# A change to a kernel

A Trainium2 kernel in raw Bass. Each change is traced through the code before it is run; then its result is given, and at the end why.

## The reference

~~~python
import numpy as np
import jax
import jax.numpy as jnp
def _softmax(x, axis=-1):
    return jax.nn.softmax(x, axis=axis)
def _gelu(x):
    return jax.nn.gelu(x, approximate=True)
def _silu(x):
    return jax.nn.silu(x)
def _sigmoid(x):
    return jax.nn.sigmoid(x)
def _layernorm(x, axis=-1, eps=1e-05):
    m = jnp.mean(x, axis=axis, keepdims=True)
    v = jnp.var(x, axis=axis, keepdims=True)
    return (x - m) / jnp.sqrt(v + eps)
def _scatter_add(tgt, idx, src, axis=0):
    return tgt.at[idx].add(src)
def _segment_sum(src, seg, n):
    return jax.ops.segment_sum(src, seg, n)
kernel_name = 'mk_seq_postln_d1_jaxref_r4_cf2db9'
def setup_inputs(seed: int=0):
    np.random.seed(seed)
    _w = jnp.asarray
    def _L0_attn_setup():
        import jax, jax.numpy as jnp
        import numpy as np
        B, L, D, H = (4, 256, 256, 16)
        HD = D // H
        MAX_LEN = 256
        SCALE = HD ** 0.5
        def _rel_idx(seq_len):
            r = jnp.arange(seq_len)
            dist = r[None, :] - r[:, None]
            return jnp.clip(dist, -MAX_LEN, MAX_LEN) + MAX_LEN
        key = jax.random.key(seed)
        ks = jax.random.split(key, 7)
        sd = 1.0 / np.sqrt(D)
        x = jax.random.normal(ks[0], (B, L, D), dtype=jnp.float32)
        Wq = jax.random.normal(ks[1], (D, D), dtype=jnp.float32) * sd
        Wk = jax.random.normal(ks[2], (D, D), dtype=jnp.float32) * sd
        Wv = jax.random.normal(ks[3], (D, D), dtype=jnp.float32) * sd
        Wo = jax.random.normal(ks[4], (D, D), dtype=jnp.float32) * sd
        pek = jax.random.normal(ks[5], (2 * MAX_LEN + 1, HD), dtype=jnp.float32) / np.sqrt(HD)
        pev = jax.random.normal(ks[6], (2 * MAX_LEN + 1, HD), dtype=jnp.float32) / np.sqrt(HD)
        return {'x': x, 'Wq': Wq, 'Wk': Wk, 'Wv': Wv, 'Wo': Wo, 'pek': pek, 'pev': pev}
    _L0_attn_in = _L0_attn_setup()
    def _L0_ffn_setup():
        import jax, jax.numpy as jnp
        import numpy as np
        DIM = 256
        HIDDEN = 768
        SCALE = 1.0 / 127.0
        def _dequant(w_int, dtype):
            return w_int.astype(dtype) * jnp.asarray(SCALE, dtype)
        key = jax.random.key(seed)
        k_x, k_g, k_u, k_d = jax.random.split(key, 4)
        x = jax.random.normal(k_x, (4, 512, DIM), dtype=jnp.float32)
        w_gate = jax.random.randint(k_g, (HIDDEN, DIM), -127, 128, dtype=jnp.int32)
        w_up = jax.random.randint(k_u, (HIDDEN, DIM), -127, 128, dtype=jnp.int32)
        w_down = jax.random.randint(k_d, (DIM, HIDDEN), -127, 128, dtype=jnp.int32)
        return {'x': x, 'w_gate': w_gate, 'w_up': w_up, 'w_down': w_down}
    _L0_ffn_in = _L0_ffn_setup()
    _d = {'L0_attn_x': _L0_attn_in['x'], 'L0_attn_Wq': _L0_attn_in['Wq'], 'L0_attn_Wk': _L0_attn_in['Wk'], 'L0_attn_Wv': _L0_attn_in['Wv'], 'L0_attn_Wo': _L0_attn_in['Wo'], 'L0_attn_pek': _L0_attn_in['pek'], 'L0_attn_pev': _L0_attn_in['pev'], 'L0_ffn_w_gate': _L0_ffn_in['w_gate'], 'L0_ffn_w_up': _L0_ffn_in['w_up'], 'L0_ffn_w_down': _L0_ffn_in['w_down']}
    _x0 = _d['L0_attn_x']
    _d['L0_attn_x'] = jax.random.normal(jax.random.fold_in(jax.random.key(seed), 1), (16, 1024, 256), dtype=_x0.dtype)
    del _x0
    return _d
def reference(L0_attn_x, L0_attn_Wq, L0_attn_Wk, L0_attn_Wv, L0_attn_Wo, L0_attn_pek, L0_attn_pev, L0_ffn_w_gate, L0_ffn_w_up, L0_ffn_w_down):
    def _L0_attn_ref(x, Wq, Wk, Wv, Wo, pek, pev):
        import jax, jax.numpy as jnp
        import numpy as np
        B, L, D, H = (4, 256, 256, 16)
        HD = D // H
        MAX_LEN = 256
        SCALE = HD ** 0.5
        def _rel_idx(seq_len):
            r = jnp.arange(seq_len)
            dist = r[None, :] - r[:, None]
            return jnp.clip(dist, -MAX_LEN, MAX_LEN) + MAX_LEN
        b, s, _ = x.shape
        def proj(W):
            return (x @ W.T).reshape(b, s, H, HD).transpose(0, 2, 1, 3)
        Q, K, V = (proj(Wq), proj(Wk), proj(Wv))
        scores = jnp.einsum('bhqd,bhkd->bhqk', Q, K) / SCALE
        idx = _rel_idx(s)
        rel_k = pek[idx]
        scores = scores + jnp.einsum('bhqd,qkd->bhqk', Q, rel_k) / SCALE
        causal = jnp.tril(jnp.ones((s, s), dtype=bool))
        scores = jnp.where(causal[None, None], scores, -jnp.inf)
        attn = jax.nn.softmax(scores, axis=-1)
        out = jnp.einsum('bhqk,bhkd->bhqd', attn, V)
        rel_v = pev[idx]
        out = out + jnp.einsum('bhqk,qkd->bhqd', attn, rel_v)
        out = out.transpose(0, 2, 1, 3).reshape(b, s, D)
        return out @ Wo.T
    def _L0_ffn_ref(x, w_gate, w_up, w_down):
        import jax, jax.numpy as jnp
        import numpy as np
        DIM = 256
        HIDDEN = 768
        SCALE = 1.0 / 127.0
        def _dequant(w_int, dtype):
            return w_int.astype(dtype) * jnp.asarray(SCALE, dtype)
        wg = _dequant(w_gate, x.dtype)
        wu = _dequant(w_up, x.dtype)
        wd = _dequant(w_down, x.dtype)
        gate = jnp.einsum('bsd,hd->bsh', x, wg)
        up = jnp.einsum('bsd,hd->bsh', x, wu)
        h = jax.nn.silu(gate) * up
        return jnp.einsum('bsh,dh->bsd', h, wd)
    x = L0_attn_x
    x = _layernorm(x + _L0_attn_ref(x, L0_attn_Wq, L0_attn_Wk, L0_attn_Wv, L0_attn_Wo, L0_attn_pek, L0_attn_pev), axis=-1)
    x = _layernorm(x + _L0_ffn_ref(x, L0_ffn_w_gate, L0_ffn_w_up, L0_ffn_w_down), axis=-1)
    return x
_drawn_inputs = setup_inputs
def setup_inputs(seed=0):
    import zlib
    import numpy as np
    out = dict(_drawn_inputs(seed))
    spreads = {}
    factors = {}
    for name, (base, spread) in spreads.items():
        noise = np.random.default_rng([zlib.crc32(name.encode()), seed]).standard_normal(out[name].shape)
        drawn = base * np.exp(spread * noise) if base else spread * noise
        out[name] = jnp.asarray(drawn.astype(out[name].dtype))
    for name, factor in factors.items():
        out[name] = (out[name] * factor).astype(out[name].dtype)
    return out
~~~

## The kernel

This version passes the check below. Parts that the changes do not touch are left out, as marked.

~~~python
from contextlib import ExitStack
import concourse.bass as bass
from concourse import mybir
ALU = mybir.AluOpType
ACT = mybir.ActivationFunctionType
F32 = mybir.dt.float32
BF16 = mybir.dt.bfloat16
I32 = mybir.dt.int32
AX = mybir.AxisListType
P = 128
HD = 16
MAXD = 256
GRP = 4
# ... lines 14 to 18 left out
ROWS = HD * len(TERMS_Q)
NEG = -1.0e30
BIG = 3.0e38
# ... lines 22 to 24 left out
ROW = GRP * MAXD
WIDE = ROW + P
# ... lines 27 to 36 left out
def project(nc, x, wq, wk, wv, pek, pev, qk_scr, v_scr):
# ... lines 38 to 40 left out
    with ExitStack() as ctx:
# ... lines 42 to 48 left out
        pv0 = sb("p_pv0", [P, HD])
# ... lines 50 to 54 left out
        v_out = sb("p_v_out", [P, 2, 2, dim // HD, 2 * HD])
# ... lines 56 to 72 left out
        def _(sp):
            for i, w in enumerate((wq, wk, wv)):
                sp.dma_start(w_in[:, i], w.rearrange("(t p) d -> p t d", p=P)).then_inc(w_loaded, 16)
            for g in range(2):
                by_row = bass.AP(pek.tensor, pek.offset, [[1, HD], [0, GRP], [1, 1]])
                sp.dma_start(pe0[g * P // 2:(g + 1) * P // 2, :], by_row).then_inc(w_loaded, 16)
            sp.dma_start(pv0[:, :], pev[0:1, :].to_broadcast([P, HD])).then_inc(w_loaded, 16)
# ... lines 80 to 154 left out
                    if j == 0 or not last:
                        transposes(r + j, 1 - j)
                    for h in range(2):
                        if j or not first:
                            pe.wait_ge(v_ready, 2 * (2 * r + j) + h - 1)
                        for t in range(2):
                            for c in range(2):
                                mm = pe.matmul(v_ps[:, h, t], x_t[:, j, c, (2 * h + t) * P:(2 * h + t + 1) * P],
                                               w_t[:, 2, c], start=(t == 0 and c == 0), stop=(c == 1),
                                               skip_group_check=True)
                        mm.then_inc(v_mm, 1)
            peeled(pe, n_iter, body)
        @block.scalar
        def _(act):
            for n in range(6):
                act.wait_ge(w_tr, n + 1)
                dst, src = w_t[:, n // 2, n % 2], tr_ps[:, n % 2, 0:dim]
                if n < 4:
                    dst = dst.rearrange("p (g d h) -> p g h d", d=HD, h=GRP)
                    src = src.rearrange("p (g h d) -> p g h d", d=HD, h=GRP)
                act.activation(dst, src, ACT.Copy).then_inc(w_ready, 1)
            def take_x(r, j):
                for c in range(2):
                    act.wait_ge(xt_mm, 2 * (2 * r + j) + c + 1)
                    act.activation(x_t[:, j, c], tr_ps[:, c], ACT.Copy).then_inc(xt_ready, 1)
            take_x(0, 0)
            def body(r, first, last):
                for j in range(2):
                    def middle(m):
                        act.wait_ge(rest_ready, 4 * (2 * r + j) + m + 1)
                        if j or not first:
                            act.wait_ge(part_saved[m], 32 * (2 * r + j))
                        act.activation(part(m, 1), rest[:, m % 2], ACT.Copy).then_inc(mid_ready, 1)
                    for m in range(4):
                        n = 4 * (2 * r + j) + m
                        act.wait_ge(pr_mm, n + 1)
                        if m >= 2 or j or not first:
                            act.wait_ge(rest_ready, n - 1)
                        if m < 2:
                            act.activation(full[:, m % 2], pr_ps[:, m % 2], ACT.Copy, scale=float(HD) ** -0.5) \
                                .then_inc(full_ready, 1)
                        else:
                            act.activation(full[:, m % 2], pr_ps[:, m % 2], ACT.Identity, bias=pe0[:, 0:1]) \
                                .then_inc(full_ready, 1)
                        if m:
                            middle(m - 1)
                    if j == 0 or not last:
                        if j or not first:
                            act.wait_ge(v_mm, 2 * (2 * r + j))
                        take_x(r + j, 1 - j)
                    middle(3)
            peeled(act, n_iter, body)
        @block.vector
        def _(dve):
            dve.wait_ge(w_loaded, 16 * 6)
            dve.wait_ge(v_pad, 1)
            def body(r, first, last):
                for j in range(2):
                    for m in range(4):
                        n = 4 * (2 * r + j) + m
                        dve.wait_ge(full_ready, n + 1)
                        if j or not first:
                            dve.wait_ge(part_saved[m], 32 * (2 * r + j))
                        dve.tensor_copy(part(m, 0), full[:, m % 2]).then_inc(hi_ready, 1)
                        dve.wait_ge(hi_ready, n + 1)
                        if m >= 2 or j or not first:
                            dve.wait_ge(lo_ready, n - 1)
                        dve.tensor_tensor(rest[:, m % 2], full[:, m % 2], part(m, 0), ALU.subtract) \
                            .then_inc(rest_ready, 1)
                    for h in range(2):
                        dve.wait_ge(v_mm, 2 * (2 * r + j) + h + 1)
                        if j or not first:
                            dve.wait_ge(v_saved[h], 16 * 4 * (2 * r + j))
                        dve.tensor_tensor(
                            v_out[:, h, :, :, 0:HD].rearrange("p t h c -> p (t h) c"),
                            v_ps[:, h].rearrange("p t (h c) -> p (t h) c", c=HD),
                            pv0[:, :].unsqueeze(1).to_broadcast([P, 2 * dim // HD, HD]), ALU.add).then_inc(v_ready, 1)
            peeled(dve, n_iter, body)
def attention(nc, qk_scr, v_scr, pek, pev, attn):
    n_iter, groups, width, seq = attn.shape
# ... lines 235 to 242 stand in the diff
    B_OLD, B_RAW, B_OWN, B_STEP = 0, ROW - P, 2 * ROW, ROW
    BIAS_W = B_OWN + GRP * MAXD
    X_OLD, X_RAW, X_OWN, X_STEP = 0, WIDE, ROW + WIDE + BAND, WIDE + P
    PROB_W = X_OWN + GRP * MAXD
    with ExitStack() as ctx:
        sb = lambda n, s, d=F32: ctx.enter_context(nc.sbuf_tensor(n, s, d))
# ... lines 249 to 255 stand in the diff
        pk_diff = sb("a_pk_diff", [HD, MAXD])
        pk_rest = sb("a_pk_rest", [HD, MAXD])
        pk_parts = sb("a_pk_parts", [HD, 3, MAXD], BF16)
        pk = sb("a_pk", [P, MAXD], BF16)
        pv_in = sb("a_pv_in", [P, 2, HD])
        pv_0 = sb("a_pv_0", [P, HD])
        pv = sb("a_pv", [P, 2, VW])
        q_s = sb("a_q", [P, 2, GRP, seq], BF16)
        k_s = sb("a_k", [P, 2, GRP, seq], BF16)
        v_s = sb("a_v", [P, 2, QB, GRP, VW])
        b_out = sb("a_b_out", [P, 2, GRP, MAXD])
        bias = sb("a_bias", [P, 3, BIAS_W])
        neg_s = sb("a_neg_s", [P, 2, BAND])
        far_neg = sb("a_far_neg", [P, GRP])
        neg_max = sb("a_neg_max", [P, GRP])
        far = [sb(f"a_far{i}", [P, GRP, n * P]) for i, n in enumerate((QB - 3, 1))]
        prob = sb("a_prob", [P, 3, PROB_W])
        wide0 = sb("a_wide0", [P, P + GRP * P])
        older = sb("a_older", [P, GRP + 1, P])
        none = sb("a_none", [P, GRP + 1, P])
        p_t = [sb(f"a_p_t{i}", [P, GRP, n * P]) for i, n in enumerate((QB, QB // 2))]
        band = sb("a_band", [P, 2, GRP, MAXD])
        band_t = sb("a_band_t", [P, 2, GRP, MAXD])
        o_t = sb("a_o_t", [P, 2, P])
        s_ps = ps("a_s_ps", [P, 2, seq])
        t_ps = ps("a_t_ps", [P, RING, 512])
        o_ps = ps("a_o_ps", [P, 512])
        id_zero, id_ready, set_ready = sem("a_id_zero"), sem("a_id_ready"), sem("a_set_ready")
# ... lines 284 to 290 stand in the diff
        old_masked, own_masked = sem("a_old_masked"), sem("a_own_masked")
        older_ready, wide_ready = sem("a_older_ready"), sem("a_wide_ready")
        p_saved, p_loaded = [sem(f"a_p_saved{i}") for i in range(4)], sem2("a_p_loaded")
        t_mm, r_mm = sem("a_t_mm"), sem("a_r_mm")
        t_evac = {"act": sem("a_t_evac_act"), "dve": sem("a_t_evac_dve")}
        r_evac = sem2("a_r_evac")
# ... lines 297 to 308 stand in the diff
        def near(qb):
            return min(qb + 1, 3)
        def spread(first, step, n):
            return bass.AP(first.tensor, first.offset, [first.ap[0], [step, n], first.ap[-1]])
        def slots(tile, at, n):
            return spread(tile[:, at:at + P], MAXD, n)
        def slot3(r, k):
            return (TILES * r + k) % 3
        def third(r, k):
            return 16 * ((TILES * r + k) // 3 + 1)
        def near_bias(r, k, h, n):
            at = B_OLD + h * MAXD + (3 - n) * B_STEP
            return spread(bias[:, slot3(r, k), at:at + P], B_STEP, n)
        def near_prob(r, k, h, n):
            if q_block(k) == 0:
                return wide0[:, (h + 1) * P:(h + 2) * P].unsqueeze(1)
            at = X_OLD + h * MAXD + (3 - n) * X_STEP
            return spread(prob[:, slot3(r, k), at:at + P], X_STEP, n)
        def prob_block(r, k, h, b):
            qb = q_block(k)
            if qb == 0:
                return wide0[:, (h + 1) * P:(h + 2) * P]
            if b <= qb - 3:
                return far[k % 2][:, h, b * P:(b + 1) * P]
            at = X_OLD + h * MAXD + (b - qb + 2) * X_STEP
            return prob[:, slot3(r, k), at:at + P]
        def wide_prob(r, k):
            return prob[:, slot3(r, k), X_RAW:X_RAW + WIDE] if q_block(k) else wide0[:, :]
        def run_of(qb):
            return ROW if qb else GRP * P
        def moved_bias(k):
            return b_out[:, k % 2].rearrange("p h j -> p (h j)")[:, 0:run_of(q_block(k))]
        def moved_band(k):
            return band[:, k % 2].rearrange("p h j -> p (h j)")[:, 0:run_of(q_block(k))]
        def band_block(k, h, n):
            if q_block(k) == 0:
                return moved_band(k)[:, h * P:(h + 1) * P]
            return band[:, k % 2, h, n * P:(n + 1) * P]
        def first_j(qb):
            return P if qb == 0 else 0
        def upto(per_tile, r, k):
            whole = sum(per_tile(q_block(t)) for t in range(TILES))
            return r * whole + (k // TILES) * whole + sum(per_tile(q_block(t)) for t in range(k % TILES))
        def t_banks(qb):
            return [range(b, min(b + 4, qb + 1)) for b in range(0, qb + 1, 4)]
        def t_engine(qb, u, i):
            return ("dve", "act")[i if qb >= 4 else u % 2]
        def band_engine(i):
            return ("dve", "act")[i]
        def t_done(eng, r, k, u, i):
            banks = lambda qb: [(h, b) for h in range(GRP) for b in range(len(t_banks(qb))) if t_engine(qb, h, b) == eng]
            of_tile = banks(q_block(k))
            return upto(lambda qb: len(banks(qb)), r, k) + (len(of_tile) if i < 0 else of_tile.index((u, i)) + 1)
        def t_made(r, k, u):
            return upto(lambda qb: GRP * len(t_banks(qb)), r, k) + (u + 1) * len(t_banks(q_block(k)))
        def pair(r, k):
            return 16 * (QB * r + k // 2 + 1)
        def quad(r, k):
# ... lines 367 to 378 stand in the diff
                for i, (at, back) in enumerate(BAND_SLOTS):
                    if u == at and ok(k - back):
                        jobs.append(("band", u, k - back, i, None))
            return jobs
        def bank_user_before(k, pos, first, last):
            users = plan(k, first, last)[pos % RING:pos:RING]
            back = 0
            while not users and back < 4:
                back += 1
                users = plan(k - back, first, last)[pos % RING::RING]
            return users[-1] if users else None
        def wait_evac(eng, r, job):
            kind, _, kk, i, head = job
            if kind == "band":
                eng.wait_ge(r_evac[i], TILES * r + kk + 1)
            elif kind == "p":
                who = t_engine(q_block(kk), head, i)
                eng.wait_ge(t_evac[who], t_done(who, r, kk, head, i))
            else:
                eng.wait_ge(b_evac, 2 * (TILES * r + kk) + i + 1)
        def steps(first, last):
            return range(-LEAD if first else 0, TILES + (DEPTH - 1 if last else 0))
        def ahead(k, u, last):
            k, u = k + (u + 1) // GRP, (u + 1) % GRP
            return (k, u) if k >= 0 and (k < TILES or not last) else None
        def read_out(eng, copy, name, r, k, u, first, last):
            for pos, (kind, uu, kk, i, head) in enumerate(plan(k, first, last)):
                if uu != u:
                    continue
                par, bank, j = kk % 2, t_ps[:, pos % RING], first_j(q_block(kk))
                by_head = bank.rearrange("p (h j) -> p h j", h=2)[:, :, j:]
                if kind == "p" and t_engine(q_block(kk), head, i) == name:
                    blocks = t_banks(q_block(kk))[i]
                    eng.wait_ge(t_mm, t_made(r, kk, head) - len(t_banks(q_block(kk))) + i + 1)
                    if valid(kk - 2, first, last):
                        eng.wait_ge(pv_mm, TILES * r + kk - 1)
                    copy(p_t[par][:, head, blocks[0] * P:(blocks[-1] + 1) * P], bank[:, 0:len(blocks) * P]) \
                        .then_inc(t_evac[name], 1)
                if kind == "band" and band_engine(i) == name:
                    eng.wait_ge(r_mm, 2 * (TILES * r + kk) + i + 1)
                    if valid(kk - 2, first, last):
                        eng.wait_ge(o_mm, TILES * r + kk - 1)
                    copy(band_t[:, par, 2 * i:2 * i + 2, j:], by_head).then_inc(r_evac[i], 1)
                if kind == "bias" and name == "act":
                    eng.wait_ge(b_mm, 2 * (TILES * r + kk) + i + 1)
                    if i == 0 and valid(kk - 2, first, last):
                        eng.wait_ge(b_saved[par], pair(r, kk - 2))
                    half = run_of(q_block(kk)) // 2
                    dst = moved_bias(kk)[:, i * half:(i + 1) * half].rearrange("p (h j) -> p h j", h=2)
                    copy(dst, by_head).then_inc(b_evac, 1)
        @block.sync
        def _(sp):
            sp.dma_start(pk_in[:, :], pek[0:MAXD + 1, :].rearrange("j d -> d j"),
                         allow_slow_non_contiguous=True).then_inc(pe_loaded, 16)
            sp.dma_start(pv_in[:, :, :], pev[1:MAXD + 1, :].rearrange("(b p) d -> p b d", p=P)).then_inc(pe_loaded, 16)
            sp.dma_start(pv_0[:, :], pev[0:1, :].to_broadcast([P, HD])).then_inc(pe_loaded, 16)
            def load_qk(r, g, some=((0, 0), (1, 0), (0, 1), (0, 2), (1, 1), (1, 2))):
                for which, n in some:
# ... lines 437 to 443 stand in the diff
            load_qk(0, 0)
            load_v(0, 0)
            sp.wait_ge(pk_step, 5)
# ... lines 447 to 457 stand in the diff
                    ok = lambda kk: valid(kk, first, last)
                    T = TILES * r + k
                    if k >= 0 and ok(k - 2):
                        par = k % 2
                        if ok(k - 4):
                            sp.wait_ge(r_mm, 2 * (T - 4) + 2)
                        sp.wait_ge(set_ready, SET)
                        sp.wait_ge(p_saved[(k - 2) % 4], quad(r, k - 2))
                        n = run_of(q_block(k - 2))
                        src = bass.AP(prob_scr.tensor, (k - 2) % 4 * P * WIDE + 1, [[n + P + 1, P], [1, n]])
                        sp.dma_start(moved_band(k - 2), src).then_inc(p_loaded[par], 16)
                    if k >= 0 and ok(k - 1):
                        sp.wait_ge(wide_ready, T)
                        n = run_of(q_block(k - 1)) + P
# ... lines 472 to 478 stand in the diff
                        sp.wait_ge(b_saved[k % 2], pair(r, k + 2))
                        qb = q_block(k + 2)
# ... lines 481 to 492 stand in the diff
                            if ok(k - 1):
                                sp.wait_ge(qk_mm, 4 * TILES * r + 4 * k)
                        if k % QB < len(LOADS):
                            load_qk(r_next if g_next == 2 else r, g_next % 2, LOADS[k % QB])
                        if k % QB == 4:
# ... lines 498 to 503 stand in the diff
                        sp.wait_ge(o_evac, T - 3)
                        row = attn[r_prev if k < 4 else r]
                        sp.dma_start(row[g, :, qb * P:(qb + 1) * P], o_t[:, par]).then_inc(stored[par], 16)
            written_out(n_iter, body)
            for par in range(2):
                sp.wait_ge(stored[par], 16 * QB * n_iter)
                sp.wait_ge(b_saved[par], 16 * QB * n_iter)
            for slot in range(4):
                sp.wait_ge(p_saved[slot], 16 * QB // 2 * n_iter)
        @block.gpsimd
        def _(pool):
            fills = ((pv[:, :, HD:VW], 0.0), (prob[:, :, :], 0.0), (wide0[:, :], 0.0), (older[:, :, :], 0.0),
                     (none[:, :, :], 0.0))
            for n, (tile, number) in enumerate(fills):
                if n:
                    pool.wait_ge(set_ready, n)
                pool.memset(tile, number).then_inc(set_ready, 1)
            pool.wait_ge(set_ready, SET)
            pool.memset(ident[:, :], 0.0).then_inc(id_zero, 1)
            pool.wait_ge(id_zero, 1)
            pool.affine_select(out=ident[:, :], in_=ident[:, :], compare_op=ALU.not_equal, fill=1.0, base=0,
                               pattern=[[-1, P]], channel_multiplier=1).then_inc(id_ready, 1)
            per_head = [[0, GRP], [1, P]]
            zero, neg = pool.to_reg(0.0), pool.to_reg(NEG)
            def widen(r, k, first, last):
                qb, T, p = q_block(k), TILES * r + k, prob[:, slot3(r, k)]
                pool.wait_ge(exp_ready, 4 * T + 4)
                if valid(k - 1, first, last):
                    pool.wait_ge(wide_ready, T)
                if qb == 0:
                    pool.sem_inc(wide_ready, 1)
                    return
                pool.sem_inc(pool_turn, 1)
                if qb >= 2:
                    pool.affine_select(out=older[:, 0:GRP], in_=slots(p, X_OLD, GRP), compare_op=ALU.is_gt,
                                       fill=zero, base=0, pattern=per_head, channel_multiplier=-1).then_inc(older_ready, 1)
                    pool.wait_ge(older_ready, upto(lambda b: int(b >= 2), r, k) + 1)
                pool.tensor_tensor(slots(p, X_RAW, GRP + 1), (older if qb >= 2 else none)[:, :, :],
                                   slots(p, X_OWN - MAXD, GRP + 1), ALU.add).then_inc(wide_ready, 1)
            def mask(r, k):
                par, qb = slot3(r, k), q_block(k)
                pool.wait_ge(b_loaded[par], third(r, k))
                pool.sem_inc(pool_turn, 1)
                if qb >= 2:
                    pool.affine_select(out=slots(bias[:, par], B_OLD, GRP), in_=slots(bias[:, par], B_RAW, GRP),
                                       compare_op=ALU.is_gt, fill=zero, base=0, pattern=per_head, channel_multiplier=-1) \
                        .then_inc(old_masked, 1)
                raw = slots(bias[:, par], B_RAW + MAXD, GRP) if qb else spread(bias[:, par, B_RAW:B_RAW + P], P, GRP)
                pool.affine_select(out=slots(bias[:, par], B_OWN, GRP), in_=raw,
                                   compare_op=ALU.is_ge, fill=neg, base=0, pattern=[[0, GRP], [-1, P]],
                                   channel_multiplier=1).then_inc(own_masked, 1)
            def body(r, first, last):
                for k in steps(first, last):
                    if k >= 0 and valid(k - 1, first, last):
                        widen(r, k - 1, first, last)
                    if k + 1 >= 0 and valid(k + 1, first, last):
                        mask(r, k + 1)
            written_out(n_iter, body)
        @block.tensor
        def _(pe):
            pe.wait_ge(id_ready, 1)
            pe.wait_ge(pk_placed, 16 * len(TERMS_K))
            pe.wait_ge(pv_ready, 1)
# ... lines 567 to 572 stand in the diff
                    e = min(c + 512, (qb + 1) * P)
                    mm = pe.matmul(s_ps[:, u % 2, c:e], q_s[0:ROWS, g, u, qb * P:(qb + 1) * P],
                                   k_s[0:ROWS, g, u, c:e], start=True, stop=True)
                mm.then_inc(qk_mm, 1)
# ... lines 577 to 583 stand in the diff
                                   q_s[0:ROWS, g, 2 * c + h, qb * P:(qb + 1) * P], pk[0:ROWS, j:],
                                   start=(h == 0), stop=True, skip_group_check=True)
                mm.then_inc(b_mm, 1)
            def values(r, k, part, first, last):
                g, qb, par = (k // QB) % 2, q_block(k), k % 2
                n = len(VALUE_SLOTS)
                if part == 0:
                    for name in ("act", "dve"):
                        pe.wait_ge(t_evac[name], t_done(name, r, k, 0, -1))
                    if k % QB == 0:
                        pe.wait_ge(v_loaded[g], 16 * (r + k // TILES + 1))
                    if valid(k - 1, first, last):
                        pe.wait_ge(o_evac, TILES * r + k)
                for j in range((qb + 1) * part // n, (qb + 1) * (part + 1) // n):
                    for h in range(GRP):
                        mm = pe.matmul(o_ps[h * VW:(h + 1) * VW, 0:P], v_s[:, g, j, h],
                                       p_t[par][:, h, j * P:(j + 1) * P], start=(j == 0), stop=False)
                if part == n - 1:
                    mm.then_inc(pv_mm, 1)
            def relative(r, k):
                par = k % 2
                for i in range(2):
                    pe.wait_ge(r_evac[i], TILES * r + k + 1)
                for n in range(first_j(q_block(k)) // P, 2):
                    for h in range(GRP):
                        mm = pe.matmul(o_ps[h * VW:(h + 1) * VW, 0:P], pv[:, n], band_t[:, par, h, n * P:(n + 1) * P],
                                       start=False, stop=(n == 1))
                mm.then_inc(o_mm, 1)
            def body(r, first, last):
                for k in steps(first, last):
                    ok = lambda kk: valid(kk, first, last)
                    jobs = plan(k, first, last)
                    for u in range(GRP):
                        if ahead(k, u, last):
                            scores(r, *ahead(k, u, last), first, last)
                        at, back = VALUE_SLOTS[-1]
                        if u == at and ok(k - back) and k >= 0:
                            values(r, k - back, len(VALUE_SLOTS) - 1, first, last)
                        for pos, job in enumerate(jobs):
                            kind, uu, kk, i, head = job
                            if uu != u:
                                continue
                            bank = t_ps[:, pos % RING]
                            before = bank_user_before(k, pos, first, last)
                            if before:
                                wait_evac(pe, r, before)
                            if kind == "bias":
                                biases(r, kk, i, bank)
                            elif kind == "p":
                                pe.wait_ge(exp_ready, 4 * (TILES * r + kk) + head + 1)
                                for n, b in enumerate(t_banks(q_block(kk))[i]):
                                    mm = pe.transpose(bank[:, n * P:(n + 1) * P],
                                                      prob_block(r, kk, head, b), ident[:, :])
                                mm.then_inc(t_mm, 1)
                            else:
                                pe.wait_ge(p_loaded[kk % 2], pair(r, kk))
                                for n in range(4):
                                    if (n % 2) * P >= first_j(q_block(kk)):
                                        mm = pe.transpose(bank[:, n * P:(n + 1) * P],
                                                          band_block(kk, 2 * i + n // 2, n % 2),
                                                          ident[:, :])
                                mm.then_inc(r_mm, 1)
                        if u == REL_SLOT[0] and ok(k - 3) and k >= 0:
                            relative(r, k - 3)
                        for part, (at, back) in enumerate(VALUE_SLOTS[:-1]):
                            if u == at and ok(k - back) and k >= 0:
                                values(r, k - back, part, first, last)
            written_out(n_iter, body)
        @block.scalar
        def _(act):
            act.wait_ge(set_ready, SET)
            def body(r, first, last):
                for k in steps(first, last):
                    ok = lambda kk: valid(kk, first, last)
                    T = TILES * r + k
                    for u in range(GRP):
                        if 0 <= k < TILES:
                            par, qb = k % 2, q_block(k)
                            lo = max(0, qb - 2) * P
                            w = (qb + 1) * P - lo
                            if ok(k - 2):
                                act.wait_ge(t_mm, t_made(r, k - 2, u))
                            if u == 0 and ok(k - 3):
                                act.wait_ge(p_saved[(k - 3) % 4], quad(r, k - 3))
                            act.wait_ge(max_ready, 4 * T + u + 1)
                            e = act.activation(near_prob(r, k, u, near(qb)),
                                               neg_s[:, u % 2, 0:w].rearrange("p (b c) -> p b c", c=P), ACT.Exp,
                                               bias=neg_max[:, u:u + 1], scale=-1.0)
                            if lo:
                                e = act.activation(far[par][:, u, 0:lo], s_ps[:, u % 2, 0:lo], ACT.Exp,
                                                   bias=neg_max[:, u:u + 1])
                            e.then_inc(exp_ready, 1)
                        read_out(act, lambda o, i: act.activation(o, i, ACT.Copy), "act", r, k, u, first, last)
                        if u == REL_SLOT[0] and ok(k - 3) and k >= 0:
                            act.wait_ge(o_mm, T - 2)
                            if ok(k - 5):
# ... lines 680 to 683 left out
        def _(dve):
# ... lines 685 to 687 left out
            dve.tensor_tensor(pv[:, :, 0:HD], pv_in[:, :, :], pv_0[:, :].unsqueeze(1).to_broadcast([P, 2, HD]),
# ... lines 689 to 697 left out
            def maximum(r, k, u):
                qb, T = q_block(k), TILES * r + k
# ... lines 700 to 706 left out
                begin = BIG
                if lo:
# ... lines 709 to 711 left out
                    begin = far_neg[:, u:u + 1]
                dve.sem_inc(dve_turn, 1)
                by_block = lambda t: t.rearrange("p (b c) -> p b c", c=P)
                dve.tensor_tensor_reduce(by_block(neg_s[:, u % 2, 0:w]), by_block(s_ps[:, u % 2, lo:lo + w]),
                                         near_bias(r, k, u, near(qb)), -1.0, begin, ALU.add, ALU.min,
                                         accum_out=neg_max[:, u:u + 1]).then_inc(max_ready, 1)
            def body(r, first, last):
                for k in steps(first, last):
                    ok = lambda kk: valid(kk, first, last)
                    T = TILES * r + k
# ... lines 722 to 726 left out
def feed_forward(nc, x, attn, wo, wg, wu, wd, out):
# ... lines 728 to 732 left out
    a_d = attn.rearrange("r g p t -> r (g p) t").rearrange("r (h w d) t -> r w h d t", w=2, d=HD)
    with ExitStack() as ctx:
# ... lines 735 to 922 left out
        def _(act):
            for n, (dst, pieces) in enumerate(weight_jobs()):
                act.wait_ge(w_tr, n + 1)
                act.activation(dst, tr_ps[:, n % 2, 0:P * len(pieces)], ACT.Copy).then_inc(w_ready, 1)
            def take(mm, ready, dst, c):
                for k in range(2):
                    act.wait_ge(mm, 2 * c + k + 1)
                    act.activation(dst[:, k], tr_ps[:, k], ACT.Copy).then_inc(ready, 1)
# ... lines 931 to 944 left out
        def _(dve):
# ... lines 946 to 949 left out
            def residual(mm, taken, dst, other, c):
                for b in range(2):
                    dve.wait_ge(mm, 2 * c + b + 1)
                    dve.tensor_tensor(dst[:, 2 * b:2 * b + 2], other[:, 2 * b:2 * b + 2], y_ps[:, b], ALU.add) \
                        .then_inc(taken, 1)
            def norm(k, c, src, taken, dst, meanwhile=None):
# ... lines 956 to 961 left out
                for t in range(CT):
                    dve.tensor_scalar(dst[:, t], src[:, t], mean[:, k, t:t + 1], rstd[:, k, t:t + 1],
# ... lines 964 to 1001 left out
def build(nc, x, wq, wk, wv, wo, pek, pev, wg, wu, wd, out):
    nb, seq, dim = x.shape
    qk_scr = nc.dram_tensor("qk_scr", (2, nb * 2, 2, 3, P // 2, seq), BF16).ap()
    v_scr = nc.dram_tensor("v_scr", (nb * 4, seq, GRP * 2 * HD), F32).ap()
    attn = nc.dram_tensor("attn_scr", (nb * 2, 2, P, seq), F32).ap()
# ... lines 1007 to 1011 left out
def kernel(**inputs):
# ... lines 1013 to 1018 left out
    for name in _INS:
        a = _np.ascontiguousarray(inputs[name])
        arrays[f"in_{name}"] = a
        args.append(nc.dram_tensor(f"in_{name}", a.shape, _mybir.dt.from_np(a.dtype), kind="ExternalInput").ap())
    out = nc.dram_tensor("out_0", inputs["L0_attn_x"].shape, _mybir.dt.float32, kind="ExternalOutput").ap()
# ... lines 1024 to 1026 left out
~~~

## The check

Each version is built for the chip and then run in the instruction-level simulator with its race detector on. The run must end, and the outputs must be finite and agree with the reference within bounds. A version can fail by a data race, a semaphore race, a deadlock, NaN or inf, wrong values, a read of memory that it has not written, or a refusal by the build. The simulator fills memory that was never written with NaN and refuses most reads of bytes that still belong to an earlier tile.

## Change 1, to the kernel above

~~~diff
--- before.py
+++ after.py
@@ -235,8 +235,9 @@
     QB = seq // P
     TILES = 2 * QB
     RING = 3
-    LEAD = 4
+    LEAD = 5
     DEPTH = 5
+    BIAS_SLOTS = 8
     SET = 5
     VW = 2 * HD
     assert QB == 8 and groups == 2 and width == GRP * VW and BAND == 3 * P
@@ -249,7 +250,7 @@
         ps = lambda n, s: ctx.enter_context(nc.psum_tensor(n, s, F32))
         sem = lambda n: ctx.enter_context(nc.semaphore(n))
         sem2 = lambda n: [sem(f"{n}{i}") for i in range(2)]
-        bias_scr = nc.dram_tensor("bias_scr", (4, P + P * WIDE), F32).ap()
+        bias_scr = nc.dram_tensor("bias_scr", (BIAS_SLOTS, P + P * WIDE), F32).ap()
         prob_scr = nc.dram_tensor("prob_scr", (4, P * WIDE), F32).ap()
         ident = sb("a_ident", [P, P])
         pk_in = sb("a_pk_in", [HD, MAXD + 1])
@@ -284,7 +285,7 @@
         pe_loaded, pk_step, pk_placed, pv_ready = sem("a_pe_loaded"), sem("a_pk_step"), sem("a_pk_placed"), sem("a_pv_ready")
         pad_saved = sem("a_pad_saved")
         pool_turn, dve_turn = sem("a_pool_turn"), sem("a_dve_turn")
-        qk_loaded, v_loaded = sem2("a_qk_loaded"), sem2("a_v_loaded")
+        q_loaded, k_loaded, v_loaded = sem2("a_q_loaded"), sem2("a_k_loaded"), sem2("a_v_loaded")
         b_mm, b_evac = sem("a_b_mm"), sem("a_b_evac")
         b_saved, b_loaded = sem2("a_b_saved"), [sem(f"a_b_loaded{i}") for i in range(3)]
         qk_mm, far_max, max_ready, exp_ready = sem("a_qk_mm"), sem("a_far_max"), sem("a_max_ready"), sem("a_exp_ready")
@@ -297,12 +298,11 @@
         pv_mm, o_mm, o_evac = sem("a_pv_mm"), sem("a_o_mm"), sem("a_o_evac")
         stored = sem2("a_stored")
         block = ctx.enter_context(nc.Block())
-        BIAS_SLOTS = (0, 2)
         P_LAG = 6
         BAND_SLOTS = ((1, 3), (2, 3))
         VALUE_SLOTS = ((0, 3), (1, 3), (2, 3))
         REL_SLOT = (3, 3)
-        LOADS = ((0, 0), (1, 0)), ((0, 1), (0, 2)), ((1, 1), (1, 2))
+        LOADS = ((0, 0), (0, 1), (0, 2)), ((1, 0), (1, 1)), ((1, 2),)
         ORDER = (7, 3, 6, 2, 5, 1, 4, 0)
         def q_block(k):
             return ORDER[k % QB]
@@ -367,12 +367,13 @@
             return 16 * (QB // 2 * r + k // 4 + 1)
         def valid(kk, first, last):
             return (kk >= 0 or not first) and (kk < TILES or not last)
+        def bias_jobs(k):
+            return ((0, k + LEAD, 0), (1, k + LEAD, 1), (2, k + LEAD + 1, 0), (3, k + LEAD + 1, 1)) if k % 2 else ()
         def plan(k, first, last):
             jobs = []
             ok = lambda kk: valid(kk, first, last)
             for u in range(GRP):
-                if ok(k + LEAD) and u in BIAS_SLOTS:
-                    jobs.append(("bias", u, k + LEAD, BIAS_SLOTS.index(u), None))
+                jobs += [("bias", u, kb, c, None) for at, kb, c in bias_jobs(k) if at == u and ok(kb)]
                 kp, head = k + (u - P_LAG) // GRP, (u - P_LAG) % GRP
                 if ok(kp):
                     jobs += [("p", u, kp, i, head) for i in range(len(t_banks(q_block(kp))))]
@@ -437,7 +438,7 @@
                     first, count, at = RUNS[which][n]
                     rows = qk_scr[which, r, g].rearrange("s (d h) t -> (s d) (h t)", h=GRP)
                     dst = (q_s, k_s)[which][first * HD:(first + count) * HD, g].rearrange("p h t -> p (h t)")
-                    sp.dma_start(dst, rows[at * HD:(at + count) * HD, :]).then_inc(qk_loaded[g], 16)
+                    sp.dma_start(dst, rows[at * HD:(at + count) * HD, :]).then_inc((q_loaded, k_loaded)[which][g], 16)
             def load_v(r, g):
                 sp.dma_start(v_s[:, g].rearrange("p b h c -> p b (h c)"),
                              v_scr[2 * r + g].rearrange("(b p) c -> p b c", p=P)).then_inc(v_loaded[g], 16)
@@ -447,11 +448,16 @@
             for i, part in enumerate(TERMS_K):
                 sp.dma_start(pk[i * HD:(i + 1) * HD, :], pk_parts[:, part]).then_inc(pk_placed, 16)
             sp.wait_ge(set_ready, SET)
-            for slot in range(4):
+            for slot in range(BIAS_SLOTS):
                 sp.dma_start(bias_scr[slot:slot + 1, 0:P], wide0[0:1, 0:P]).then_inc(pad_saved, 16)
                 pads = bias_scr[slot, P:P + P * WIDE].rearrange("(q c) -> q c", c=WIDE)[:, ROW:WIDE]
                 sp.dma_start(pads, wide0[:, 0:P]).then_inc(pad_saved, 16)
-            sp.wait_ge(pad_saved, 16 * 8)
+            sp.wait_ge(pad_saved, 16 * 2 * BIAS_SLOTS)
+            def save_bias(r, kb):
+                sp.wait_ge(b_evac, 2 * (TILES * r + kb) + 2)
+                n = run_of(q_block(kb))
+                rows = bias_scr[kb % BIAS_SLOTS, P:P + P * (n + P)].rearrange("(q c) -> q c", c=n + P)
+                sp.dma_start(rows[:, 0:n], moved_bias(kb)).then_inc(b_saved[kb % 2], 16)
             def body(r, first, last):
                 r_prev, r_next = r - 1, r + 1
                 for k in steps(first, last):
@@ -472,7 +478,7 @@
                         rows = prob_scr[(k - 1) % 4, 0:P * n].rearrange("(q c) -> q c", c=n)
                         sp.dma_start(rows, wide_prob(r, k - 1)).then_inc(p_saved[(k - 1) % 4], 16)
                     if k + 2 >= 0 and ok(k + 2):
-                        par, slot = slot3(r, k + 2), (k + 2) % 4
+                        par, slot = slot3(r, k + 2), (k + 2) % BIAS_SLOTS
                         if ok(k - 1):
                             sp.wait_ge(max_ready, 4 * T)
                             sp.wait_ge(set_ready, SET)
@@ -481,12 +487,8 @@
                         n, at = (WIDE, P - 1) if qb else (GRP * P, 2 * P - 1)
                         src = bass.AP(bias_scr.tensor, slot * (P + P * WIDE) + at, [[run_of(qb) + P - 1, P], [1, n]])
                         sp.dma_start(bias[:, par, B_RAW:B_RAW + n], src).then_inc(b_loaded[par], 16)
-                    if ok(k + LEAD):
-                        par = (k + LEAD) % 2
-                        sp.wait_ge(b_evac, 2 * TILES * r + 2 * (k + LEAD) + 2)
-                        n = run_of(q_block(k + LEAD))
-                        rows = bias_scr[(k + LEAD) % 4, P:P + P * (n + P)].rearrange("(q c) -> q c", c=n + P)
-                        sp.dma_start(rows[:, 0:n], moved_bias(k + LEAD)).then_inc(b_saved[par], 16)
+                    if k % 2 and ok(k + LEAD):
+                        save_bias(r, k + LEAD)
                     g_next = k // QB + 1
                     if 0 <= k < TILES and (g_next == 1 or not last):
                         if k % QB == 0:
@@ -498,6 +500,8 @@
                             if ok(k - 5):
                                 sp.wait_ge(o_mm, T - 4)
                             load_v(r_next if g_next == 2 else r, g_next % 2)
+                    if k % 2 and ok(k + LEAD + 1):
+                        save_bias(r, k + LEAD + 1)
                     if k >= 0 and ok(k - 4):
                         par = k % 2
                         qb, g = q_block(k - 4), ((k - 4) % TILES) // QB
@@ -567,6 +571,8 @@
             def scores(r, k, u, first, last):
                 g, qb = (k // QB) % 2, q_block(k)
                 unit = 4 * (TILES * r + k) + u
+                if k % QB == 0 and u == 0:
+                    pe.wait_ge(k_loaded[g], 16 * 3 * (r + k // TILES + 1))
                 if not (first and 4 * k + u < 2):
                     pe.wait_ge(exp_ready, unit - 1)
                 for c in range(0, (qb + 1) * P, 512):
@@ -577,7 +583,7 @@
             def biases(r, k, c, bank):
                 g, qb = (k // QB) % 2, q_block(k)
                 if k % QB == 0 and c == 0:
-                    pe.wait_ge(qk_loaded[g], 16 * 6 * (r + k // TILES + 1))
+                    pe.wait_ge(q_loaded[g], 16 * 3 * (r + k // TILES + 1))
                 j = first_j(qb)
                 for h in range(2):
                     mm = pe.matmul(bank[:, h * MAXD + j:(h + 1) * MAXD],
~~~

### Trace

1. The diff, hunk by hunk.
 - `LEAD` goes 4→5, and a new `BIAS_SLOTS = 8` is added.
 - `bias_scr` goes from 4 to 8 DRAM slots of `P + P * WIDE` floats.
 - `qk_loaded` splits into `q_loaded` and `k_loaded`, two semaphores each.
 - The tuple `BIAS_SLOTS = (0, 2)` is removed. `LOADS` is reordered so that all of q comes first.
 - `bias_jobs` is new, and `plan` places four bias jobs on odd k.
 - `load_qk` increments the semaphore of its own tensor.
 - The pad initialisation runs over 8 slots, with a wait of 256. `save_bias` is new.
 - The bias load takes slot `(k + 2) % BIAS_SLOTS`.
 - Saves happen on odd k, one before the q/k loads and one after the v load.
 - `scores` waits on `k_loaded`, and `biases` waits on `q_loaded`.

2. Does every tile get its bias once? `steps` begins at -5. Python gives -5 % 2 = 1, so k=-5 makes tiles 0 and 1, k=-3 makes 2 and 3, k=-1 makes 4 and 5, k=1 makes 6 and 7, and k=9 makes 14 and 15. In a non-last iteration k=11, 13 and 15 make 16..21, which are the next iteration's 0..5, and that iteration resumes at k=1 with 6 and 7. The order is ascending, so `b_evac >= 2*(TILES*r+kb)+2` counts correctly.

3. PSUM ring. At k=-5 there are four jobs, at positions 0..3. Position 3 shares bank 0 with position 0, and `bank_user_before` slices `[0:3:3]`, giving position 0. At k=-3, position 0 looks back past the empty plan(-4) to plan(-5)`[0::3]`, whose last entry is position 3. At k=0 with first false, plan(-1) equals the previous iteration's plan(15). `wait_evac` covers each reuse.

4. q loads. `q_loaded[g] >= 48*(r + k//TILES + 1)`: the initial `load_qk(0, 0)` gives 48 on q and 48 on k. Tile 8's bias runs on PE at k=3. SP issues all three q pieces at k=0, so the total is 48 for g=1. Tile 16's bias at k=11 needs 96 on g=0, and the three pieces at k=8 bring it there. Every wait asks for the full total issued, so no partial mix of DMAs can meet it.

5. k loads. Scores of tile 8, u=0 run at k=7, u=3. The k pieces go out at k=1 (two) and k=2 (one). Tile 16's first score runs at k=15, with its pieces at k=9 and 10. Overwriting: at k=8 SP waits `qk_mm >= 64r+32`, after every score of tiles 0..7 in group 0. Their bias matmuls came earlier on PE, and the Trainium skill's TensorE page says matmuls complete in program order. That closes the reuse.

6. Does `b_saved` become ambiguous? Formerly SP waited for the save of k+2 before issuing the save of k+4. Now the save of an even tile k+4 is issued at step k-1, ahead of SP's wait for `pair(r, k+2)` at step k. However, `read_out` for tile k+4 waits `b_saved[par] >= pair(r, kk - 2)` before its copy, and `save_bias` waits on the `b_evac` which follows that copy. So save k+2 has fully counted before k+4 is issued, and only one save per parity is in flight. `b_out` reuse closes by the same wait.

7. Reuse of a scratch slot: tile kb overwrites the slot of kb-8, which was read by the load at step kb-10. The pool's `mask` waited `b_loaded` for that tile, and DVE's maximum of later tiles follows the pool's ordered work. ACT waits `max_ready` of tile kb-5 or kb-6 before the evacuation that frees the save. That is ordered.

8. Deadlock. SP at odd k now waits for ACT's u=3 read-out before storing tile k-4. ACT at step k, u=3 needs the store of k-5, issued at SP step k-1, which relies on nothing of ACT later than its step k-1. PE's band job of k-3 needs the load issued at SP step k-1. The bias load for k+2 needs the save from step k-3 or k-4. No wait points back, so there is no cycle.

9. Contents of the scratch slots. The initialisation writes a head of 128 floats per slot and, viewing the rest as rows of 1152, columns 1024..1151. `save_bias` fills `[0:n]` in rows of `n + P`. For qb≥1, n=1024 and the stride is 1152, so data and pads tile the slot. For qb=0, `run_of` gives 512 and the stride is 640. Who writes columns 512..639 of a 640-float row? `ORDER[7]` is 0, so qb=0 falls on k%8=7. With four slots, tile 7 used slot 3, and tile 3 (qb=2) had already filled that slot with 1152-float rows, so those bytes were written. With eight slots, tiles 7, 15, 23... all use slot 7, and no other tile uses it. Tile 3 goes to slot 3.

10. Is the gap read? The load for qb=0 has `n, at = (GRP * P, 2 * P - 1)`, i.e. 512 and 255, with partition step 639. Partition 0 reads slot offsets 255..766. Less the head of 128, that is row 0 columns 127..638. Tile 7's save wrote 0..511 of row 0, and the next row starts at 640. The initialisation's first pad is 1024..1151. So offsets 512..638 (127 floats) have no writer. Partition 1 starts at column 126 of row 1 (640..1279) and reads columns 512..637 there, offsets 1152..1277, again outside the pad 1024..1151. Most low partitions do the same.

11. Do those values matter numerically? They land in head 3 at c > p, where `affine_select` takes `fill=neg`. `near_bias` for n=1 reads B_OWN, the masked copy. A true select keeps NaN out of the result, so the final output could still be right. But the DMA reads DRAM that the kernel never wrote, and the pool instruction then takes those NaN-filled elements as input. For the wide layout the pads likewise land only in masked places, so the pad writes serve only to make those reads defined. The new slot map defeats them for slot 7.

12. Weighing. The queues, semaphores and PSUM ring hold. The unwritten read is certain on every schedule: SP loads tile 7's bias at k=5 from slot 7, whose inter-row gap was never filled. It is met as a read of unwritten memory. A report as NaN on the way is the near alternative, and a pass remains possible only if the scratch read is not tracked and the select hides it. The forecast is a failure by reading memory never written.

Verdict before the run: it reads memory that it has not written, or goes out of bounds (chance of passing: 12 in 100).

### Result

The version produced NaN or inf.

~~~text
NonfiniteError: bias_scr has 7281 nan elements, 11.10992431640625%
~~~

## Trying a fix

Steps 9 and 10 found it. The message's 7281 NaNs are 11.1099% of 65536, exactly the 128 × 512 elements of a `qb == 0` load from `bias_scr`. Slot 7 needs pads in its own 640-float rows; initialising them there leaves all eight slots intact.

~~~diff
--- before.py
+++ after.py
@@ -451,5 +451,6 @@
             for slot in range(BIAS_SLOTS):
                 sp.dma_start(bias_scr[slot:slot + 1, 0:P], wide0[0:1, 0:P]).then_inc(pad_saved, 16)
-                pads = bias_scr[slot, P:P + P * WIDE].rearrange("(q c) -> q c", c=WIDE)[:, ROW:WIDE]
+                n = run_of(q_block(slot))
+                pads = bias_scr[slot, P:P + P * (n + P)].rearrange("(q c) -> q c", c=n + P)[:, n:n + P]
                 sp.dma_start(pads, wide0[:, 0:P]).then_inc(pad_saved, 16)
             sp.wait_ge(pad_saved, 16 * 2 * BIAS_SLOTS)
~~~

`BIAS_SLOTS` equals `QB`, so each slot always serves one block and one row width. Slots 0 to 6 keep their old pads; slot 7 gets columns 512 to 639 of every row, and its loads reach column 638 at most. The number of DMAs and the wait for 256 stay the same. The remaining risk is a fault in the new save order or scratch reuse that the early stop hid; the waits traced for both appear to hold, so a pass is likely. Chance of passing: 86 in 100.

The patched version passed the check.

The run confirms that pads in slot 7's own row width let the bias loads, save order and scratch reuse through the simulator; the patched version was not run on a chip. The patch cures the fault at its writer: it adds no wait and no DMA and gives up nothing of the change. The run tests the masking of the pad values only with finite pads; it does not show that the masking would keep NaN out.

## Why change 1 failed

The deciding rule comes from the check: memory that was never written holds NaN. Masking a value later does not make the read of it defined.

Before the change `% 4` protected these lines. Tile 3 (`qb` 2) wrote 1024 columns of each 1152-wide row of slot 3 before tile 7 used it, and the setup pads held the other 128.

On a chip the stale values fall in head 3 at c > p, which `affine_select` replaces with `neg`. So likely only the checker objects.

The trace in hindsight. The cause was right, but the reported class was not the one forecast. Steps 9 and 10 decided it. Step 12 is false in "It is met as a read of unwritten memory": the run reported NaN, the alternative that step had placed second. Step 11's masking argument agrees with the code, but the failing run stopped on NaN in `bias_scr` and does not test it. Step 8's store wait and step 7's DVE ordering touch left-out lines. The patched version keeps the new slots, semaphores and job placement, so its pass settles those doubts for the simulator only.

To carry over. When a change gives scratch slots a new modulus, list which tile shapes now share each slot and check that every gap a skewed read crosses is still written, by the setup or by an earlier tile with wider rows.
